# A change to a kernel

A Trainium2 kernel in raw Bass. Each change is traced through the code before it is run; then its result is given, and at the end why.

## The inputs

From the reference program:

~~~python
kernel_name = 'mk_decoder_preln_d1_seqx_r4_06ee3f'
~~~

The reference program's inputs, by name, type and shape:

~~~text
x: float32 [2, 1024, 256]
ctx_1024: float32 [2, 77, 256]
mask_BxS2_ik0: int32 [2, 77]
L0_attn_W_in: float32 [256, 4096]
L0_attn_b_in: float32 [4096]
L0_attn_W_out: float32 [1024, 256]
L0_attn_b_out: float32 [256]
L0_xattn_Wq: float32 [256, 256]
L0_xattn_bq: float32 [256]
L0_xattn_Wk: float32 [256, 256]
L0_xattn_bk: float32 [256]
L0_xattn_Wv: float32 [256, 256]
L0_xattn_bv: float32 [256]
L0_xattn_Wo: float32 [256, 256]
L0_xattn_bo: float32 [256]
L0_ffn_gate_w: float32 [8, 256]
L0_ffn_rms_w: float32 [256]
L0_ffn_W1: float32 [8, 704, 256]
L0_ffn_W2: float32 [8, 704, 256]
L0_ffn_W3: float32 [8, 256, 704]
~~~

## The kernel

This version passes the check below. Parts that the changes do not touch are left out, as marked.

~~~python
from contextlib import ExitStack
import concourse.bass as bass
from concourse import mybir
ALU = mybir.AluOpType
ACT = mybir.ActivationFunctionType
AX = mybir.AxisListType
F32 = mybir.dt.float32
F32R = mybir.dt.float32r
U32 = mybir.dt.uint32
P = 128
B, T, D = 2, 1024, 256
H, DH = 16, 64
DC = D // P
NT = B * T // P
SB = T // P
HALF = T // 2
G = B * H
PAIRS = G // 2
EPS_D, EPS_LN, EPS_RMS = 1e-4, 1e-5, 1e-6
XH, XD = 16, D // 16
KC = 77
HPB = 4
HPC = XH // DC
LOGITS = ((0, 0, 0, 6), (1, 0, 6, 2), (1, 2, 8, 4), (2, 0, 12, 4))
LBANKS = ((0, 0, 6), (1, 6, 6), (2, 12, 4))
E, DE = 8, 704
NC = -(-DE // P)
DEH = DE // 2
ET = 2 * NT + E
NEG = -1e9
C_ID, C_SEL, C_SCALE, C_ONE, C_LO, C_HM, C_IOTA, C_UNIT, C_W = 0, 128, 192, 193, 194, 195, 203, 211, 212
R_TRI, R_ONES, R_POS, R_TILE, R_STEP, R_EXCL, R_SIGN, R_TOK = 0, P, 2 * P, 3 * P, 3 * P + ET, 3 * P + ET + NT, 3 * P + ET + NT + 9 * E, 3 * P + ET + NT + 10 * E
R_W = R_TOK + NT
def constants(np):
    c = np.zeros((P, C_W), np.float32)
    c[:, C_ID:C_ID + P] = np.eye(P)
    c[0:64, C_SEL:C_SEL + 2] = 0.25
    c[64:128, C_SEL + 34:C_SEL + 36] = 1.0
    c[0:64, C_SCALE] = -2.0
    c[64:128, C_SCALE] = 1.0
    c[[66, 67, 96, 97], C_ONE] = 1.0
    c[[65, 99], C_LO] = -1.0
    c[np.arange(P), C_HM + np.arange(P) // XD] = 1.0
    c[:, C_IOTA:C_IOTA + E] = np.arange(E)
    c[:, C_UNIT] = 1.0
    return c
def router_constants(np):
    c = np.zeros((P, R_W), np.float32)
    c[:, R_TRI:R_TRI + P] = np.triu(np.ones((P, P)), 1)
    c[:, R_ONES:R_ONES + P] = 1.0
    c[:, R_POS:R_POS + P] = np.arange(P)
    c[:, R_TILE:R_TILE + ET] = np.arange(ET)
    c[:, R_STEP:R_STEP + NT] = np.arange(NT) * P
    c[:, R_STEP] = -1.0
    c[:, R_EXCL:R_EXCL + 9 * E] = np.tril(np.ones((9, E)), -1).reshape(-1)
    c[:, R_SIGN:R_SIGN + E - 1] = [(-1) ** k for k in range(E - 1)]
    c[:, R_TOK:R_TOK + NT] = np.arange(P)[:, None] + P * np.arange(NT)
    return c
def program(nc, x, ctx_t, mask, w_in, b_in, w_out, w_x, b_cols, rows_in, gate_w, w1, w2, w3, consts, r_consts, out):
    with ExitStack() as ctx:
        def sb(name, shape, dt=F32):
            return ctx.enter_context(nc.sbuf_tensor(name, shape, dt))
        def psum(name, shape, dt=F32):
            return ctx.enter_context(nc.psum_tensor(name, shape, dt))
        def sem(name):
            return ctx.enter_context(nc.semaphore(name))
        ps_s = psum("ps_s", [P, 2, T])
        ps_o = psum("ps_o", [P, T])
        ps_p = psum("ps_p", [P, T])
        h_t = nc.dram_tensor("h_t", [PAIRS, P, T], F32, kind="Internal").ap()
        y_rows = nc.dram_tensor("y_rows", [NT * P, D], F32, kind="Internal").ap()
        o_rows = nc.dram_tensor("o_rows", [ET * P, D], F32, kind="Internal").ap()
# ... lines 73 to 84 left out
        qk = sb("qk", [P, T])
# ... lines 86 to 90 left out
        norms = sb("norms", [P, T])
        norms_hi = sb("norms_hi", [P, T], F32R)
        vg = sb("vg", [P, 2, T])
        v_aug = sb("v_aug", [P, 2, SB, P])
# ... lines 95 to 104 left out
        brow = sb("brow", [P, 4, D])
# ... lines 106 to 138 left out
        room_at = [0]
        def take(n):
            room_at[0] += n
            return room[:, room_at[0] - n:room_at[0]]
        x_sb = take(NT * D).rearrange("p (n d) -> p n d", d=D)
# ... lines 144 to 152 left out
        s_up = rinv[:, 0:DE]
        o_sb = norms[:, 0:2 * D].rearrange("p (s d) -> p s d", s=2)
        x_first = wts[:, 1, 0:4, :].rearrange("p a (b d) -> p (a b) d", d=D)
        zeros = wts[:, 1, 4:4 + E * D // T, :].rearrange("p a (b d) -> p (a b) d", d=D)
        room_at[0] = tile_at
        w_o = take(H // 2 * D).rearrange("p (q n) -> p q n", n=D)
        rc = take(R_W)
        assert room_at[0] <= w_at
        room_at[0] = tile_at
        a17 = take((NT + 1) * E).rearrange("p (n e) -> p n e", e=E)
        over = take(E * NT).rearrange("p (e n) -> p e n", e=E)
        nt_e = take(E)
        ex_t = take(9 * E).rearrange("p (k e) -> p k e", e=E)
        starts = take(9)
        st128 = take(E)
        past = take(ET * (E - 1)).rearrange("p (i e) -> p i e", e=E - 1)
        tab_f = take(2 * ET + 10)
        base = take(NT * E).rearrange("p (n e) -> p n e", e=E)
        pick = take(NT * E).rearrange("p (n e) -> p n e", e=E)
        slot_f = take(2 * NT)
        hl_f = take(4 * NT)
        assert room_at[0] <= tile_at + H // 2 * D
        oh_lo = [v.rearrange("p a b t -> p (a b t)").rearrange("p (n s) -> p n s", s=P) if k == 0 else
                 v.rearrange("p a t -> p (a t)").rearrange("p (n s) -> p n s", s=P)
                 for k, v in enumerate((v_aug[:], vg[:]))]
        oh_hi = [v[:, 0:NT * ET].rearrange("p (n e) -> p n e", e=ET) for v in (norms, qk)]
        o_tok = room[:, w_at:w_at + 2 * NT * D].rearrange("p (k n d) -> p k n d", k=2, n=NT)
        pairs_i = sb("pairs_i", [P, 1], mybir.dt.int32)
        slot_n = sb("slot_n", [P, 2 * NT], U32)
        tab_i = sb("tab_i", [P, 2 * ET + 10], mybir.dt.int32)
        slot_i = sb("slot_i", [P, 2 * NT], U32)
        hl_i = sb("hl_i", [P, 4 * NT], U32)
        tok_i = sb("tok_i", [P, ET], U32)
        tok_now = sb("tok_now", [P, 2], U32)
        names = ("x_in", "c_in", "stats_ok", "aggr_ok", "std_ok", "rstd_ok", "xn_ok", "tr_ok", "xnt_ok",
# ... lines 188 to 200 left out
        S_ = type("Sems", (), s)
# ... lines 202 to 204 left out
        def rs_rows(par):
            return slice(64, 128) if par == 0 else slice(0, 64)
        def v_rows(par):
            return slice(0, 64) if par == 0 else slice(64, 128)
        @block.sync
        def _(sp):
# ... lines 211 to 219 left out
            for k in range(4):
                sp.dma_start(brow[:, k], rows_in[k:k + 1].partition_broadcast(P)).then_inc(S_.c_in, 16)
            sp.dma_start(mask_i[:], mask.partition_broadcast(P)).then_inc(S_.c_in, 16)
            sp.dma_start(gate_sb[:], gate_w.rearrange("(c p) e -> p c e", p=P)).then_inc(S_.c_in, 16)
            def load_head(g, col):
                if not (isinstance(g, int) and g == 0):
                    sp.wait_ge(S_.ws_ok, 2 * g)
                src = w_in.rearrange("(c p) n -> p c n", p=P)[:, :, bass.ds(col, 4 * DH)]
                sp.dma_start(w_raw[:], src).then_inc(S_.w_in, 16)
            def store_pair(p):
                sp.wait_ge(S_.x_in, 16)
                sp.wait_ge(S_.h_ok, 2 * p + 2)
                sp.dma_start(h_t[bass.ds(p, 1)].rearrange("a p t -> p (a t)"), h_pair[:]).then_inc(S_.h_out, 16)
            load_head(0, 0)
            sp.wait_ge(S_.zero_ok, 1)
# ... lines 235 to 239 left out
                with sp.Fori(max(p0, 2), p0 + H // 2) as p:
                    for par in range(2):
                        load_head(2 * p + par, ((p - p0) * 2 + par) * 4 * DH)
                    store_pair(p - 2)
            store_pair(PAIRS - 2)
            sp.wait_ge(S_.av_done, G - 1)
            sp.dma_start(x_sb, x.rearrange("b (n p) d -> p (b n) d", p=P)).then_inc(S_.x2_in, 16)
            sp.dma_start(rc, r_consts).then_inc(S_.rc_in, 16)
            sp.dma_start(w_o, w_out.rearrange("(q p) n -> p q n", p=P)).then_inc(S_.wo_in, 16)
            store_pair(PAIRS - 1)
            sp.wait_ge(S_.h_out, 16 * PAIRS)
            def load_tile(i):
                src = h_t.rearrange("(b q) p t -> b p q t", b=B)[bass.ds((i >> 3) & 1, 1), :, :, bass.ds((i & 7) * P, P)]
                sp.dma_start(h_tile, src.rearrange("b p q t -> p (b q) t")).then_inc(S_.ht_in, 16)
            def store_rows(i):
                sp.wait_ge(S_.x_in, 16)
                sp.wait_ge(S_.y_ok, i + 1)
                sp.dma_start(y_rows[bass.ds(i * P, P)], y_n).then_inc(S_.yr_out, 16)
            def load_expert(e, slot):
                for k, w in enumerate((w1, w2)):
                    sp.dma_start(w12[:, slot, k], w[bass.ds(e, 1)].rearrange("e (c p) n -> p (e c) n", p=P)).then_inc(S_.e_in, 16)
                sp.dma_start(w3_sb[:, slot, 0:NC - 1], w3[bass.ds(e, 1), 0:(NC - 1) * P].rearrange(
                    "e (n p) d -> p (e n) d", p=P)).then_inc(S_.e_in, 16)
                sp.dma_start(w3_sb[0:DE - (NC - 1) * P, slot, NC - 1], w3[bass.ds(e, 1), (NC - 1) * P:DE].rearrange(
                    "e p d -> p (e d)")).then_inc(S_.e_in, 16)
            load_tile(0)
            load_expert(0, 0)
            sp.wait_ge(S_.e_in, 64)
            load_expert(1, 1)
            for i in range(1, 4):
                sp.wait_ge(S_.y_mm, i)
                load_tile(i)
            with sp.Fori(4, NT) as i:
                store_rows(i - 4)
                sp.wait_ge(S_.x_in, 16)
                sp.wait_ge(S_.y_mm, i)
                load_tile(i)
            for i in range(NT - 4, NT):
                store_rows(i)
            sp.wait_ge(S_.tab_ok, 1)
            with sp.Fori(1, E // 2) as e2:
                for slot in range(2):
# ... lines 282 to 286 left out
            for k in range(4):
                t = slice(k * NT // 4, (k + 1) * NT // 4)
                sp.wait_ge(S_.acc_ok, k + 1)
                sp.dma_start(out.rearrange("b (n p) d -> p (b n) d", p=P)[:, t], x_sb[:, t]).then_inc(S_.done, 16)
            sp.wait_ge(S_.done, 64)
        @block.tensor
        def _(pe):
# ... lines 294 to 325 left out
            def project_qk(g, p, par, first):
                pe.wait_ge(S_.ws_ok, 2 * g + 2)
                if not first:
                    pe.wait_ge(S_.v_ok, g - 1)
                project(g, p, par, 0)
            def square_norms(g):
                pe.wait_ge(S_.qk_ok, g + 1)
                pe.wait_ge(S_.sq_ok, g + 1)
                for th in range(2):
                    mm = pe.matmul(ps_p[64:128, th * HALF:(th + 1) * HALF], cst[:, C_SEL:C_SEL + 64],
                                   qk_sq[:, th * HALF:(th + 1) * HALF], start=True, stop=True)
                mm.then_inc(S_.norm_mm, 1)
            def project_vg(g, p, par, last):
                if last:
                    pe.wait_ge(S_.v_ok, g)
                else:
                    pe.wait_ge(S_.norms_ok, g + 2)
                project(g, p, par, 1)
            def turn_v(g, par):
                pe.wait_ge(S_.c_in, 256)
                pe.wait_ge(S_.vg_ok, g + 1)
                for b in range(SB):
                    mm = pe.transpose(ps_p[:, b * DH:(b + 1) * DH], vg[0:64, par, b * P:(b + 1) * P],
                                      cst[0:64, C_ID:C_ID + 64])
                mm.then_inc(S_.v_turned, 1)
# ... lines 351 to 375 left out
            def head(g, p, par, n, last=False):
                for b in range(SB):
                    distances(g, b, n == 0)
                    if b == 1 and not last:
                        project_qk(g + 1, p + par, 1 - par, n == 0)
                    if n >= 1 and 2 <= b <= 5:
                        values(g - 1, 1 - par, b - 2, n == 1)
                    if b == 3 and not last:
                        square_norms(g + 1)
                    if b == 4:
                        project_vg(g, p, par, last)
                if n >= 1:
                    values(g - 1, 1 - par, 4, False)
                turn_v(g, par)
                for b in range(5, SB):
                    if n >= 1:
                        values(g - 1, 1 - par, b, False)
# ... lines 393 to 425 left out
            def query(i):
                pe.wait_ge(S_.xnt2_ok, i + 1)
                for c in range(DC):
                    for cc in range(DC):
                        mm = pe.matmul(bank_b[:, c * P:(c + 1) * P], w_x_sb[:, 0, cc, c * P:(c + 1) * P], xn2_t[:, cc, :],
                                       start=cc == 0, stop=cc == DC - 1)
                mm.then_inc(S_.q_mm, 1)
# ... lines 433 to 444 left out
            def turn_p(i, k, n):
                if k == 0:
                    pe.wait_ge(S_.exp_ok, i + 1)
                if n >= 1 or k >= 2:
                    pe.wait_ge((S_.pta_ok, S_.ptd_ok)[k % 2], 2 * i + k // 2)
                for j in range(HPB):
                    mm = pe.transpose(ps_p[0:KC, (k % 2) * HALF + j * P:(k % 2) * HALF + (j + 1) * P], lg[:, HPB * k + j, :], ident)
                mm.then_inc(S_.pt_mm, 1)
# ... lines 453 to 461 left out
            def turn_o(i):
                pe.wait_ge(S_.o_ok, i + 1)
                for c in range(DC):
                    mm = pe.transpose(bank_x[:, c * P:(c + 1) * P], o_x.rearrange("p h d -> p (h d)")[:, c * P:(c + 1) * P], ident)
                mm.then_inc(S_.ot_mm, 1)
            def x_out(i):
                pe.wait_ge(S_.ot_ok, i + 1)
                for c in range(DC):
                    mm = pe.matmul(bank_x[:, 0:D], o_t[:, c, :], w_x_sb[:, 3, c, :], start=c == 0, stop=c == DC - 1)
                mm.then_inc(S_.out_mm, 1)
            def turn_y(i, queries):
                pe.wait_ge(S_.y_ok, i + 1)
                if queries:
                    pe.wait_ge(S_.qt_ok, i + 3)
                for c in range(DC):
                    mm = pe.transpose(bank_b[:, c * P:(c + 1) * P], y_n[:, c * P:(c + 1) * P], ident)
                mm.then_inc(S_.yt_mm, 1)
            def gates(i):
                pe.wait_ge(S_.yt_ok, i + 1)
                for c in range(DC):
                    mm = pe.matmul(bank_b[:, 0:E], y_tile[:, c, :], gate_sb[:, c, :], start=c == 0, stop=c == DC - 1)
                mm.then_inc(S_.gl_mm, 1)
            def step(t, n, s1=True, s2=True, s3=True, s4=True):
                if s3:
                    turn_p(t - 2, 0, n - 2)
                    turn_p(t - 2, 1, n - 2)
                if s2:
                    turn_x(t - 1, n - 1)
                if s3:
                    turn_p(t - 2, 2, n - 2)
                    turn_p(t - 2, 3, n - 2)
                if s2:
                    query(t - 1)
                    logits(t - 1, n - 1)
                if s3:
                    x_values(t - 2, n - 2)
                if s1:
                    attn_out(t, 0, n)
                if s4:
                    turn_y(t - 3, s2)
                if s3:
                    turn_o(t - 2)
                if s1:
                    attn_out(t, 1, n)
                if s4:
                    gates(t - 3)
                if s3:
                    x_out(t - 2)
            for t in range(4):
                step(t, t, s2=t >= 1, s3=t >= 2, s4=t >= 3)
            with pe.Fori(4, NT) as t:
                step(t, 4)
            for t in range(NT, NT + 3):
                step(t, 4, s1=False, s2=t <= NT, s3=t <= NT + 1)
            pe.wait_ge(S_.rc_in, 16)
            pe.wait_ge(S_.a_ok, 1)
            pe.wait_ge(S_.l_ok, NT)
            rank = ps_s[:, 0, 0:(NT + 1) * E]
            a_flat = a17.rearrange("p n e -> p (n e)")
            pe.matmul(rank, rc[:, R_TRI:R_TRI + P], a_flat, start=True, stop=True)
            for j in range(1, NT + 1):
                mm = pe.matmul(rank[:, j * E:], rc[:, R_ONES:R_ONES + P], a_flat[:, 0:(NT + 1 - j) * E], start=False,
                               stop=True, skip_group_check=True)
            mm.then_inc(S_.rank_mm, 1)
            pe.wait_ge(S_.oh2_ok, 1)
            for r in range(2 * NT):
                mm = pe.matmul(ps_s[:, 0, 512:512 + ET], oh_lo[r // NT][:, r % NT], oh_hi[r // NT][:, r % NT], start=r == 0, stop=r == 2 * NT - 1)
            mm.then_inc(S_.tok_mm, 1)
            def turn_in(i, par, k):
                pe.wait_ge((S_.yg_even, S_.yg_odd)[par], 16 * (k + 1))
                if not (isinstance(i, int) and i == 0):
                    pe.wait_ge(S_.ytt_ok, i)
                for c in range(DC):
                    mm = pe.transpose(ps_o[:, c * P:(c + 1) * P], y_in[:, par, c * P:(c + 1) * P], ident)
                mm.then_inc(S_.yt2_mm, 1)
            def up_gate(i, par, j, slot, lead):
                if not lead:
                    pe.wait_ge(S_.hm_ok, 2 * i + j - 1)
                for k in range(2):
                    for c in range(DC):
                        mm = pe.matmul(ps_s[:, k, j * HALF:j * HALF + DEH], y_tt[:, par, c],
                                       w12[:, bass.ds(slot, 1), k, c, j * DEH:(j + 1) * DEH], start=c == 0, stop=c == DC - 1)
                mm.then_inc(S_.ug_mm, 1)
# ... lines 545 to 567 left out
            def slot_of(i):
                return pe.value_load(tab_i[0:1, bass.ds(ET + i, 1)], min_val=0, max_val=1)
            def expert_tile(i, par, k, n, last=False):
                slot = slot_of(i)
                count = pe.value_load(tab_i[0:1, bass.ds(i, 1)], min_val=64, max_val=64 * E)
# ... lines 573 to 596 left out
        def _(dve):
# ... lines 598 to 625 left out
            def head_of(p, par):
                return (p & (H // 2 - 1)) * 2 + par
            def copy_qk(g, p, par, first):
                dve.wait_ge(S_.qk_proj, g + 1)
                if not first:
                    dve.wait_ge(S_.hi2_ok, 2 * g)
                dve.tensor_scalar(qk[:], ps_p[:], b_qk[:, bass.ds(head_of(p, par), 1)], cst[:, C_SCALE:C_SCALE + 1],
                                  ALU.add, ALU.mult).then_inc(S_.qk_ok, 1)
# ... lines 634 to 642 left out
            def copy_norms(g):
                dve.wait_ge(S_.norm_mm, g + 1)
                dve.tensor_scalar(norms[64:128], ps_p[64:128], cst[64:128, C_ONE:C_ONE + 1], None,
                                  ALU.add).then_inc(S_.norms_ok, 1)
                dve.wait_ge(S_.norms_ok, g + 1)
                dve.tensor_copy(norms_hi[64:128], norms[64:128]).then_inc(S_.norms_hi_ok, 1)
            def low_norms(g):
                dve.wait_ge(S_.norms_hi_ok, g + 1)
                dve.scalar_tensor_tensor(out=qb[64:96], in0=norms_hi[64:96].bitcast(F32), scalar=cst[64:96, C_LO:C_LO + 1],
                                         in1=norms[64:96], op0=ALU.mult, op1=ALU.add)
                dve.scalar_tensor_tensor(out=kb[64:96], in0=norms_hi[96:128].bitcast(F32), scalar=cst[96:128, C_LO:C_LO + 1],
                                         in1=norms[96:128], op0=ALU.mult, op1=ALU.add).then_inc(S_.split_ok, 1)
            def copy_vg(g, p, par, n):
                dve.wait_ge(S_.vg_proj, g + 1)
                if n >= 2:
                    dve.wait_ge(S_.gr_ok, g - 1)
                dve.tensor_scalar(vg[:, par], ps_p[:], b_vg[:, bass.ds(head_of(p, par), 1)], None, ALU.add).then_inc(S_.vg_ok, 1)
            def copy_v(g, par):
                dve.wait_ge(S_.v_turned, g + 1)
                dve.tensor_copy(v_aug[:, par, :, v_rows(par)],
                                ps_p[:, 0:SB * DH].rearrange("p (b d) -> p b d", d=DH)).then_inc(S_.v_ok, 1)
            def copy_values(g):
                dve.wait_ge(S_.av_done, g + 1)
                dve.tensor_copy(o_raw[:], ps_o[:]).then_inc(S_.oraw_ok, 1)
            def guard(g, par, b):
                dve.wait_ge(S_.s_ready, 8 * g + b + 1)
                dve.tensor_scalar(wts[:, par, b, :], ps_s[:, b % 2, :], 0.0, None, ALU.max).then_inc(S_.max_ok, 1)
            def gate(g, p, par, first):
                dve.wait_ge(S_.gr_ok, g + 1)
                if par == 0 and not first:
                    dve.wait_ge(S_.h_out, 16 * p)
                dve.tensor_tensor(h_pair[v_rows(par)], o_raw[v_rows(par)], g_r[64:128], ALU.mult).then_inc(S_.h_ok, 1)
            def head(g, p, par, n, last=False):
                if n >= 2:
                    copy_values(g - 2)
                for b in range(SB):
                    guard(g, par, b)
                    if b == 1 and not last:
                        copy_qk(g + 1, p + par, 1 - par, False)
                    if b == 3 and not last:
                        copy_norms(g + 1)
                    if b == 4:
                        copy_vg(g, p, par, n)
                        if n >= 2:
                            gate(g - 2, p - 1, par, False if not isinstance(p, int) else p == 1)
                if not last:
                    split(g + 1, False)
                    low_norms(g + 1)
                copy_v(g, par)
# ... lines 692 to 713 left out
            dve.wait_ge(S_.zero_out, 16)
            head(1, 0, 1, 1)
            head(2, 1, 0, 2)
            head(3, 1, 1, 2)
            with dve.Fori(2, PAIRS - 1) as p:
                head(2 * p, p, 0, 2)
                head(2 * p + 1, p, 1, 2)
            head(G - 2, PAIRS - 1, 0, 2)
            head(G - 1, PAIRS - 1, 1, 2, last=True)
            for par in range(2):
                dve.wait_ge(S_.h_ok, G - 2 + par)
                copy_values(G - 2 + par)
                gate(G - 2 + par, PAIRS - 1, par, False)
            bank_a, bank_b, bank_x = ps_o[:, 0:512], ps_o[:, 512:1024], ps_s[:, 1, 512:1024]
            def xt(i):
                return x_sb[:, bass.ds(i, 1), :].rearrange("p a d -> p (a d)")
            def residual(i, n):
                dve.wait_ge(S_.y_mm, i + 1)
                if n == 0:
                    dve.wait_ge(S_.xb_ok, 1)
                else:
                    dve.wait_ge(S_.x1b_ok, i)
                dve.tensor_tensor(x1s[:], xt(i), bank_a[:, 0:D], ALU.add).then_inc(S_.x1_ok, 1)
                dve.wait_ge(S_.x1_ok, i + 1)
                dve.bn_stats(st2[:, 0, :], x1s[:]).then_inc(S_.st_ok, 1)
                dve.wait_ge(S_.xb_ok, 1)
                if n >= 1:
                    dve.wait_ge(S_.r1_ok, i)
                dve.wait_ge(S_.st_ok, i + 1)
                dve.bn_aggr(mv2[:, 0, :], st2[:, 0, :]).then_inc(S_.mv_ok, 1)
            def norm_x(i, n):
                dve.wait_ge(S_.r1_ok, i + 1)
                dve.wait_ge(S_.mv_ok, i + 1)
                if n >= 1:
                    dve.wait_ge(S_.xt_mm, i)
                dve.tensor_scalar(xn2, x1s[:], mv2[:, 0, 0:1], r2[:, 0:1], ALU.subtract, ALU.mult).then_inc(S_.xn2_ok, 1)
            def copy_xt(i):
                dve.wait_ge(S_.xt_mm, i + 1)
                dve.tensor_copy(xn2_t.rearrange("p c t -> p (c t)"), bank_b[:, 0:D]).then_inc(S_.xnt2_ok, 1)
            def copy_q(i):
                dve.wait_ge(S_.q_mm, i + 1)
                for c in range(DC):
                    q = dve.tensor_scalar(q_t[:, c], bank_b[:, c * P:(c + 1) * P], b_qk_x[:, c:c + 1], XD ** -0.5, ALU.add, ALU.mult)
                q.then_inc(S_.qt_ok, 1)
# ... lines 758 to 772 left out
            def probs_t(i, k, n):
                dve.wait_ge(S_.pt_mm, 4 * i + k + 1)
                if n >= 1:
                    dve.wait_ge(S_.avx_mm, i)
                dve.tensor_copy(p_t[:, HPB * k:HPB * (k + 1), :].rearrange("p h t -> p (h t)"),
                                ps_p[0:KC, HALF:2 * HALF]).then_inc(S_.ptd_ok, 1)
            def divide(i):
                dve.wait_ge(S_.avx_mm, i + 1)
                av = bank_x[:, 0:XH * (XD + 1)].rearrange("p (h d) -> p h d", d=XD + 1)
                dve.reciprocal(den[:], av[:, :, XD]).then_inc(S_.den_ok, 1)
                dve.wait_ge(S_.den_ok, i + 1)
                dve.tensor_tensor(o_x, av[:, :, 0:XD], den[:].unsqueeze(2).broadcast_to([P, XH, XD]), ALU.mult).then_inc(S_.o_ok, 1)
            def copy_o(i):
                dve.wait_ge(S_.ot_mm, i + 1)
                dve.tensor_copy(o_t.rearrange("p c t -> p (c t)"), bank_x[:, 0:D]).then_inc(S_.ot_ok, 1)
# ... lines 788 to 795 left out
            def moments2(i):
                dve.wait_ge(S_.xb_ok, 1)
                dve.wait_ge(S_.st2_ok, i + 1)
                dve.bn_aggr(mv2[:, 1, :], st2[:, 1, :]).then_inc(S_.mv2_ok, 1)
            def norm_x2(i, n):
                dve.wait_ge(S_.r2_ok, i + 1)
                if n >= 1:
                    dve.wait_ge(S_.base_ok, i)
                dve.tensor_scalar(xin, x2s[:], mv2[:, 1, 0:1], r2[:, 1:2], ALU.subtract, ALU.mult).then_inc(S_.xin_ok, 1)
            def expert_in(i, n):
                dve.wait_ge(S_.r3_ok, i + 1)
                if n >= 1:
                    dve.wait_ge(S_.yr_out, 16 * i)
                dve.scalar_tensor_tensor(out=y_n, in0=xin, scalar=r2[:, 2:3], in1=brow[:, 3], op0=ALU.mult,
                                         op1=ALU.mult).then_inc(S_.y_ok, 1)
            def copy_y(i):
                dve.wait_ge(S_.yt_mm, i + 1)
                dve.tensor_copy(y_tile.rearrange("p c t -> p (c t)"), bank_b[:, 0:D]).then_inc(S_.yt_ok, 1)
            def copy_gates(i):
                dve.wait_ge(S_.gl_mm, i + 1)
                dve.tensor_copy(gl[:, bass.ds(i, 1), :].rearrange("p a e -> p (a e)"), bank_b[:, 0:E]).then_inc(S_.gl_ok, 1)
            def step(t, n, s1=True, s2=True, s3=True, s4=True):
                if s3:
                    probs_t(t - 2, 1, n - 2)
                if s2:
                    copy_xt(t - 1)
                if s4:
                    norm_x2(t - 3, n - 3)
                if s3:
                    probs_t(t - 2, 3, n - 2)
                if s2:
                    copy_q(t - 1)
                if s4:
                    expert_in(t - 3, n - 3)
                if s2:
                    mask_max(t - 1, n - 1)
                if s3:
                    divide(t - 2)
                if s4:
                    copy_y(t - 3)
                if s3:
                    copy_o(t - 2)
                if s1:
                    residual(t, n)
                if s4:
                    copy_gates(t - 3)
                if s3:
                    residual2(t - 2, n - 2)
                if s1:
                    norm_x(t, n)
                if s3:
                    moments2(t - 2)
            for t in range(4):
                step(t, t, s2=t >= 1, s3=t >= 2, s4=t >= 3)
            with dve.Fori(4, NT) as t:
                step(t, 4)
            for t in range(NT, NT + 3):
                step(t, 4, s1=False, s2=t <= NT, s3=t <= NT + 1)
            dve.wait_ge(S_.gl_ok, NT)
            for i in range(NT):
                q = dve.max(top[:, i, :], gl[:, i, :])
            q.then_inc(S_.top_ok, 1)
            dve.wait_ge(S_.top_ok, 1)
            dve.tensor_tensor(pw[:, 0], top[:, :, 1], top[:, :, 0], ALU.subtract).then_inc(S_.dlt_ok, 1)
# ... lines 860 to 864 left out
            dve.wait_ge(S_.pe_ok, 1)
            dve.tensor_scalar(pw[:, 2], pw[:, 1], 1.0, None, ALU.add).then_inc(S_.pw_ok, 1)
            dve.wait_ge(S_.pw_ok, 1)
            dve.reciprocal(pw[:, 3], pw[:, 2]).then_inc(S_.pw_ok, 1)
            dve.wait_ge(S_.pw_ok, 2)
            dve.tensor_tensor(pw[:, 4], pw[:, 3], pw[:, 1], ALU.mult).then_inc(S_.pw_ok, 1)
            dve.wait_ge(S_.topf_ok, 1)
            for k in range(2):
                q = dve.tensor_tensor(w_full[:, k], cst[:, C_IOTA:C_IOTA + E].unsqueeze(1).broadcast_to([P, NT, E]),
                                      top_f[:, :, k:k + 1].broadcast_to([P, NT, E]), ALU.is_equal)
            q.then_inc(S_.oh_ok, 1)
            dve.wait_ge(S_.oh_ok, 1)
            dve.memset(a17[:, NT], 0.0)
            dve.tensor_tensor(a17[:, 0:NT], w_full[:, 0], w_full[:, 1], ALU.add).then_inc(S_.a_ok, 1)
            dve.wait_ge(S_.rc_in, 16)
            dve.wait_ge(S_.rank_mm, 1)
            dve.tensor_tensor(over, ps_s[:, 0, NT * E:(NT + 1) * E].unsqueeze(2).broadcast_to([P, E, NT]),
                              rc[:, R_STEP:R_STEP + NT].unsqueeze(1).broadcast_to([P, E, NT]), ALU.is_gt).then_inc(S_.rt_ok, 1)
            dve.wait_ge(S_.rt_ok, 1)
            dve.tensor_reduce(nt_e, over, AX.X, ALU.add).then_inc(S_.rt_ok, 1)
            dve.wait_ge(S_.rt_ok, 2)
            dve.tensor_tensor(ex_t, nt_e.unsqueeze(1).broadcast_to([P, 9, E]),
                              rc[:, R_EXCL:R_EXCL + 9 * E].rearrange("p (k e) -> p k e", e=E), ALU.mult).then_inc(S_.rt_ok, 1)
            dve.wait_ge(S_.rt_ok, 3)
            dve.tensor_reduce(starts, ex_t, AX.X, ALU.add).then_inc(S_.rt_ok, 1)
            dve.wait_ge(S_.rt_ok, 4)
            dve.tensor_scalar(st128, starts[:, 0:E], float(P), None, ALU.mult).then_inc(S_.rt_ok, 1)
            dve.tensor_tensor(past, rc[:, R_TILE:R_TILE + ET].unsqueeze(2).broadcast_to([P, ET, E - 1]),
                              starts[:, 1:E].unsqueeze(1).broadcast_to([P, ET, E - 1]), ALU.is_ge).then_inc(S_.rt_ok, 1)
            dve.wait_ge(S_.rt_ok, 5)
            dve.tensor_tensor(base, ps_s[:, 0, 0:NT * E].rearrange("p (n e) -> p n e", e=E),
                              st128.unsqueeze(1).broadcast_to([P, NT, E]), ALU.add).then_inc(S_.rt_ok, 1)
            dve.wait_ge(S_.rt_ok, 7)
            dve.tensor_reduce(tab_f[:, 0:ET], past, AX.X, ALU.add).then_inc(S_.rt_ok, 1)
            dve.tensor_tensor(pick, w_full[:, 0], base, ALU.mult).then_inc(S_.rt_ok, 1)
            dve.wait_ge(S_.rt_ok, 9)
            dve.tensor_scalar(tab_f[:, 0:ET], tab_f[:, 0:ET], 1.0, 64.0, ALU.add, ALU.mult)
            dve.tensor_tensor(past, past, rc[:, R_SIGN:R_SIGN + E - 1].unsqueeze(1).broadcast_to([P, ET, E - 1]), ALU.mult)
            dve.tensor_reduce(slot_f[:, 0:NT], pick, AX.X, ALU.add).then_inc(S_.rt_ok, 1)
            dve.wait_ge(S_.rt_ok, 10)
            dve.tensor_reduce(tab_f[:, ET:2 * ET], past, AX.X, ALU.add)
            dve.tensor_copy(tab_f[:, 2 * ET:2 * ET + 9], starts)
            dve.tensor_scalar(tab_f[:, 2 * ET + 9:], starts[:, E:E + 1], -3.0, None, ALU.add)
            dve.tensor_tensor(pick, w_full[:, 1], base, ALU.mult).then_inc(S_.rt_ok, 1)
            dve.wait_ge(S_.rt_ok, 11)
            dve.tensor_reduce(slot_f[:, NT:], pick, AX.X, ALU.add).then_inc(S_.rt_ok, 1)
            dve.tensor_copy(tab_i[:], tab_f).then_inc(S_.rt_ok, 1)
            dve.wait_ge(S_.rt_ok, 13)
            dve.tensor_scalar(pairs_i[:], tab_i[:, 2 * ET + 9:], 1, None, ALU.logical_shift_right).then_inc(S_.tab_ok, 1)
            dve.tensor_copy(slot_i[:], slot_f).then_inc(S_.slot_ok, 1)
            dve.wait_ge(S_.slot_ok, 1)
            dve.tensor_scalar(hl_i[:, 0:2 * NT], slot_i[:], P.bit_length() - 1, None, ALU.logical_shift_right)
            dve.tensor_scalar(hl_i[:, 2 * NT:], slot_i[:], P - 1, None, ALU.bitwise_and).then_inc(S_.hl_ok, 1)
            dve.wait_ge(S_.hl_ok, 1)
            dve.tensor_copy(hl_f, hl_i[:]).then_inc(S_.hl_ok, 1)
            dve.wait_ge(S_.hl_ok, 2)
            for k in range(2):
                q = dve.tensor_tensor(oh_hi[k], rc[:, R_TILE:R_TILE + ET].unsqueeze(1).broadcast_to([P, NT, ET]),
                                      hl_f[:, k * NT:(k + 1) * NT].unsqueeze(2).broadcast_to([P, NT, ET]), ALU.is_equal)
            q.then_inc(S_.hl_ok, 1)
            for k in range(2):
                dve.tensor_tensor(oh_lo[k], rc[:, R_POS:R_POS + P].unsqueeze(1).broadcast_to([P, NT, P]),
                                  hl_f[:, (2 + k) * NT:(3 + k) * NT].unsqueeze(2).broadcast_to([P, NT, P]), ALU.is_equal)
            dve.wait_ge(S_.hl_ok, 3)
            for k in range(2):
                q = dve.tensor_tensor(oh_hi[k], oh_hi[k], rc[:, R_TOK:R_TOK + NT].unsqueeze(2).broadcast_to([P, NT, ET]), ALU.mult)
            q.then_inc(S_.oh2_ok, 1)
            dve.wait_ge(S_.tok_mm, 1)
            dve.tensor_copy(tok_i[:], ps_s[:, 0, 512:512 + ET]).then_inc(S_.tok_ok, 1)
            def copy_in(i, par, n):
                dve.wait_ge(S_.yt2_mm, i + 1)
                if n >= 2:
                    dve.wait_ge(S_.ug_mm, 2 * i - 2)
                dve.tensor_copy(y_tt[:, par].rearrange("p c t -> p (c t)"), ps_o[:, 0:D]).then_inc(S_.ytt_ok, 1)
            def gated(i, par, j, n):
                dve.wait_ge(S_.silu_ok, 2 * i + j + 1)
                if j == 0 and n >= 2:
                    dve.wait_ge(S_.th_b, i - 1)
                t = slice(j * DEH, (j + 1) * DEH)
                dve.tensor_tensor(h_sb[:, par, t], s_up[:, t], ps_s[:, 1, j * HALF:j * HALF + DEH], ALU.mult).then_inc(S_.hm_ok, 1)
            def copy_h(i, par, n):
                dve.wait_ge(S_.th_b, i + 1)
                if n >= 2:
                    dve.wait_ge(S_.w3_mm, i - 1)
                m = DE - (NC - 1) * P
                dve.tensor_copy(h_tt[:, par, 4], ps_p[:, 4 * P:5 * P])
                dve.tensor_copy(h_tt[0:m, par, 5], ps_p[0:m, 5 * P:6 * P]).then_inc(S_.htd_ok, 1)
            def expert_tile(i, par, n, last=False):
                gated(i, par, 0, n)
                if n >= 1:
                    copy_h(i - 1, 1 - par, n - 1)
                gated(i, par, 1, n)
                if not last:
                    copy_in(i + 1, 1 - par, n + 1)
# ... lines 959 to 996 left out
            def chunk(par, c):
                return wts[:, par, 2 * c:2 * c + 2, :].rearrange("p b t -> p (b t)")
            def rows(g, par, first):
                act.wait_ge(S_.oraw_ok, g + 1)
                if not first:
                    act.wait_ge(S_.gr_ok, g)
                act.activation(rinv[64:128], o_raw[rs_rows(par)], ACT.Ln, bias=eps_d[rs_rows(par), 0:1]).then_inc(S_.rln_ok, 1)
                act.wait_ge(S_.rln_ok, g + 1)
                act.activation(rinv[64:128], rinv[64:128], ACT.Exp, scale=-1.0).then_inc(S_.r_ok, 1)
            def head(g, par, n):
                for c in range(4):
                    act.wait_ge(S_.max_ok, 8 * g + 2 * c + 2)
                    act.activation(chunk(par, c), chunk(par, c), ACT.Sqrt).then_inc(S_.sqrt_ok, 1)
                act.preload_act_table_set("natural_log_exp_and_others")
                def ln(c):
                    act.wait_ge(S_.sqrt_ok, 4 * g + c + 1)
                    act.activation(chunk(par, c), chunk(par, c), ACT.Ln, bias=eps_d[:, 0:1]).then_inc(S_.ln_ok, 1)
                def exp(c):
                    act.wait_ge(S_.ln_ok, 4 * g + c + 1)
                    act.activation(chunk(par, c), chunk(par, c), ACT.Exp, scale=-2.0).then_inc(S_.w_ok, 1)
                ln(0)
                for c in range(4):
                    if c < 3:
                        ln(c + 1)
                    if n >= 1 and c == 3:
                        rows(g - 1, 1 - par, n == 1)
                    exp(c)
                if n >= 1 and 3 == 4:
                    rows(g - 1, 1 - par, n == 1)
# ... lines 1026 to 1031 left out
            def probs_t(i, k, n):
                act.wait_ge(S_.pt_mm, 4 * i + k + 1)
                if n >= 1:
                    act.wait_ge(S_.avx_mm, i)
                act.activation(p_t[:, HPB * k:HPB * (k + 1), :].rearrange("p h t -> p (h t)"), ps_p[0:KC, 0:HALF],
                               ACT.Copy).then_inc(S_.pta_ok, 1)
            def rstd_of(i, src, dst, scale, eps, logged, ready):
                act.activation(dst, src, ACT.Ln, bias=eps[:, 0:1], scale=scale).then_inc(logged, 1)
                act.wait_ge(logged, i + 1)
                act.activation(dst, dst, ACT.Exp, scale=-0.5).then_inc(ready, 1)
            def step(t, n, s1=True, s2=True, s3=True, s4=True):
                if s3:
                    probs_t(t - 2, 0, n - 2)
                if s4:
                    i = t - 3
                    act.wait_ge(S_.mv2_ok, i + 1)
                    if n >= 4:
                        act.wait_ge(S_.xin_ok, i)
                    rstd_of(i, mv2[:, 1, 1:2], r2[:, 1:2], 1.0, eps_ln, S_.lr2, S_.r2_ok)
                if s3:
                    probs_t(t - 2, 2, n - 2)
                if s4:
                    act.wait_ge(S_.xin_ok, i + 1)
                    if n >= 4:
                        act.wait_ge(S_.y_ok, i)
                    act.activation(sq_junk, xin, ACT.Square, accum_out=r2[:, 3:4]).then_inc(S_.ms_ok, 1)
                    act.wait_ge(S_.ms_ok, i + 1)
                    rstd_of(i, r2[:, 3:4], r2[:, 2:3], 1.0 / D, eps_rms, S_.lr3, S_.r3_ok)
                if s2:
                    act.wait_ge(S_.sub_ok, t)
                    act.activation(lg, lg, ACT.Exp).then_inc(S_.exp_ok, 1)
                if s1:
                    act.wait_ge(S_.mv_ok, t + 1)
                    if n >= 1:
                        act.wait_ge(S_.xn2_ok, t)
                    rstd_of(t, mv2[:, 0, 1:2], r2[:, 0:1], 1.0, eps_ln, S_.lr1, S_.r1_ok)
# ... lines 1068 to 1075 left out
            def silu(i, j, n):
                act.wait_ge(S_.ug_mm, 2 * i + j + 1)
                if n >= 1:
                    act.wait_ge(S_.hm_ok, 2 * i + j - 1)
                act.activation(s_up[:, j * DEH:(j + 1) * DEH], ps_s[:, 0, j * HALF:j * HALF + DEH],
                               ACT.Silu).then_inc(S_.silu_ok, 1)
            def copy_h(i, par, n):
                act.wait_ge(S_.th_a, i + 1)
                if n >= 2:
                    act.wait_ge(S_.w3_mm, i - 1)
                act.activation(h_tt[:, par, 0:4].rearrange("p n t -> p (n t)"), ps_p[:, 0:4 * P], ACT.Copy).then_inc(S_.hta_ok, 1)
            def copy_out(i, par, k, n):
                act.wait_ge(S_.w3_mm, i + 1)
                if n >= 2:
                    act.wait_ge((S_.os_even, S_.os_odd)[par], 16 * k)
                act.activation(o_sb[:, par], ps_o[:, HALF:HALF + D], ACT.Copy).then_inc(S_.o_ok2, 1)
            def expert_tile(i, par, k, n):
                silu(i, 0, n)
                if n >= 1:
                    copy_h(i - 1, 1 - par, n - 1)
                silu(i, 1, n)
                if n >= 1:
                    copy_out(i - 1, 1 - par, k if par else k - 1, n - 1)
# ... lines 1099 to 1110 left out
        def _(pool):
            unit = cst[:, C_UNIT:C_UNIT + 1].broadcast_to([P, T])
            def split_w(g, par, before, n):
# ... lines 1114 to 1118 left out
                raw, hi, lo = (w.rearrange("p c n -> p (c n)") for w in (w_raw[:], w_hi[:, par], w_lo[:, par]))
                pool.tensor_tensor(hi, raw, unit[:, 0:DC * 4 * DH], ALU.mult).then_inc(S_.ws_ok, 1)
                pool.wait_ge(S_.ws_ok, 2 * g + 1)
                pool.tensor_tensor(lo, raw, hi.bitcast(F32), ALU.subtract).then_inc(S_.ws_ok, 1)
            def squares(g, first, before):
                pool.wait_ge(S_.qk_ok, g + 1)
                pool.wait_ge(*before)
                if not first:
                    pool.wait_ge(S_.norm_mm, g)
                pool.tensor_tensor(qk_sq[:], qk[:], qk[:], ALU.mult).then_inc(S_.sq_ok, 1)
            def gate_rows(g, par, first, before):
                pool.wait_ge(*before)
                pool.wait_ge(S_.r_ok, g + 1)
                if not first:
                    pool.wait_ge(S_.h_ok, g)
                pool.tensor_tensor(g_r[64:128], vg[64:128, par], rinv[64:128], ALU.mult).then_inc(S_.gr_ok, 1)
            def high(g, first, before):
                pool.wait_ge(*before)
                if not first:
                    pool.wait_ge(S_.s_ready, 8 * g)
                pool.tensor_tensor(qb[0:64], qk[0:64], unit[0:64], ALU.mult).then_inc(S_.hi2_ok, 1)
                pool.wait_ge(S_.hi2_ok, 2 * g + 1)
                pool.tensor_tensor(ka[0:64], qk[64:128], unit[64:128], ALU.mult).then_inc(S_.hi2_ok, 1)
            def head(g, par, n):
                squares(g + 1, False, (S_.hi2_ok, 2 * g + 2))
                if n >= 2:
                    gate_rows(g - 2, par, n == 2, (S_.sq_ok, g + 2))
                split_w(g + 2, par, (S_.gr_ok, g - 1) if n >= 2 else (S_.sq_ok, g + 2), 2)
                high(g + 1, False, (S_.ws_ok, 2 * g + 6))
# ... lines 1148 to 1154 left out
            with pool.Fori(2, PAIRS - 1) as p:
                for par in range(2):
                    head(2 * p + par, par, 4)
            squares(G - 1, False, (S_.hi2_ok, 2 * G - 2))
            gate_rows(G - 4, 0, False, (S_.sq_ok, G))
            high(G - 1, False, (S_.gr_ok, G - 3))
            gate_rows(G - 3, 1, False, (S_.hi2_ok, 2 * G))
            gate_rows(G - 2, 0, False, (S_.gr_ok, G - 2))
            gate_rows(G - 1, 1, False, (S_.gr_ok, G - 1))
            pool.wait_ge(S_.x2_in, 16)
            pool.wait_ge(S_.gr_ok, G)
            pool.tensor_tensor(x_sb, x_sb, brow[:, 0:1].broadcast_to([P, NT, D]), ALU.add).then_inc(S_.xb_ok, 1)
            def step(t, s1=True, s2=True, s4=True):
                if s4:
                    i = t - 3
                    x2 = x_sb[:, bass.ds(i, 1), :].rearrange("p a d -> p (a d)")
                    pool.wait_ge(S_.xin_ok, i + 1)
                    pool.tensor_tensor(x2, x2s[:], xin, ALU.add).then_inc(S_.base_ok, 1)
                if s2:
                    pool.wait_ge(S_.lmax_ok, t)
                    pool.tensor_tensor(lg, lg, lmax[:].unsqueeze(2).broadcast_to([P, XH, KC]), ALU.subtract).then_inc(S_.sub_ok, 1)
                if s1:
                    x1 = x_sb[:, bass.ds(t, 1), :].rearrange("p a d -> p (a d)")
                    pool.wait_ge(S_.xn2_ok, t + 1)
                    pool.tensor_tensor(x1, x1s[:], brow[:, 2], ALU.add).then_inc(S_.x1b_ok, 1)
            for t in range(4):
                step(t, s2=t >= 1, s4=t >= 3)
            with pool.Fori(4, NT) as t:
                step(t)
            for t in range(NT, NT + 3):
                step(t, s1=False, s2=t <= NT)
            def fetch(k, par, n):
                i = 2 * k + par
                q = (S_.yg_even, S_.yg_odd)[par]
                now = (S_.now_even, S_.now_odd)[par] if n else S_.now_first
                pool.wait_ge(S_.tok_ok, 1)
                if n >= 1:
                    pool.wait_ge(q, 16 * k)
                    pool.wait_ge(S_.yt2_mm, i - 1)
                pool.tensor_copy(tok_now[:, par:par + 1], tok_i[:, bass.ds(i, 1)]).then_inc(now, 1)
                pool.wait_ge(S_.slot_ok, 1)
                pool.wait_ge(now, k if n else par + 1)
                pool.indirect_dma_start(out=y_in[:, par], out_offset=None, in_=y_rows,
                                        in_offset=bass.IndirectOffsetOnAxis(ap=tok_now[:, par:par + 1], axis=0)).then_inc(q, 16)
            def store(k, par):
                i = 2 * k + par
                pool.wait_ge(S_.x_in, 16)
                pool.wait_ge(S_.o_ok2, i + 1)
                pool.dma_start(o_rows[bass.ds(i * P, P)], o_sb[:, par]).then_inc((S_.os_even, S_.os_odd)[par], 16)
# ... lines 1204 to 1221 left out
def kernel(x, ctx_1024, mask_BxS2_ik0, L0_attn_W_in, L0_attn_b_in, L0_attn_W_out, L0_attn_b_out,
# ... lines 1223 to 1247 left out
    args = [nc.dram_tensor(f"in_{n}", v.shape, mybir.dt.from_np(v.dtype), kind="ExternalInput").ap() for n, v in laid_out.items()]
    out = nc.dram_tensor("out_y", (B, T, D), F32, kind="ExternalOutput").ap()
# ... lines 1250 to 1253 left out
~~~

## The check

Each version is built for the chip and then run in the instruction-level simulator with its race detector on. The run must end, and the outputs must be finite and agree with the reference within bounds. A version can fail by a data race, a semaphore race, a deadlock, NaN or inf, wrong values, a read of memory that it has not written, or a refusal by the build. The simulator fills memory that was never written with NaN and refuses most reads of bytes that still belong to an earlier tile. The race detector takes semaphore waits and drains, with what follows from them, as order. Queue order serves between TensorE's matmuls and transposes, except in the row-tile case below; on another engine it does not order a compute instruction's write after an earlier compute instruction's read, whatever the distance. It also counts as data races, when nothing orders them, two engines on one PSUM bank and 32-partition quadrant, reads included; two matmuls from different row tiles of one tiling mode into one bank and quadrant; and two Pool instructions in which different Q7 cores both read or both write the same 16 partitions, the cores being counted from each operand's start partition. A wait on an engine's compute instruction covers its earlier compute instructions. Most reads of SBUF or PSUM bytes last written under another tensor's name are refused, padding included.

## Change 1, to the kernel above

~~~diff
--- before.py
+++ after.py
@@ -246,8 +246,6 @@
             sp.dma_start(x_sb, x.rearrange("b (n p) d -> p (b n) d", p=P)).then_inc(S_.x2_in, 16)
             sp.dma_start(rc, r_consts).then_inc(S_.rc_in, 16)
             sp.dma_start(w_o, w_out.rearrange("(q p) n -> p q n", p=P)).then_inc(S_.wo_in, 16)
-            store_pair(PAIRS - 1)
-            sp.wait_ge(S_.h_out, 16 * PAIRS)
             def load_tile(i):
                 src = h_t.rearrange("(b q) p t -> b p q t", b=B)[bass.ds((i >> 3) & 1, 1), :, :, bass.ds((i & 7) * P, P)]
                 sp.dma_start(h_tile, src.rearrange("b p q t -> p (b q) t")).then_inc(S_.ht_in, 16)
@@ -262,13 +260,19 @@
                     "e (n p) d -> p (e n) d", p=P)).then_inc(S_.e_in, 16)
                 sp.dma_start(w3_sb[0:DE - (NC - 1) * P, slot, NC - 1], w3[bass.ds(e, 1), (NC - 1) * P:DE].rearrange(
                     "e p d -> p (e d)")).then_inc(S_.e_in, 16)
+            sp.wait_ge(S_.split_ok, G)
+            sp.wait_ge(S_.sq_ok, G)
+            sp.wait_ge(S_.hi2_ok, 2 * G)
+            sp.wait_ge(S_.h_out, 16 * PAIRS // B)
             load_tile(0)
+            store_pair(PAIRS - 1)
             load_expert(0, 0)
             sp.wait_ge(S_.e_in, 64)
             load_expert(1, 1)
             for i in range(1, 4):
                 sp.wait_ge(S_.y_mm, i)
                 load_tile(i)
+            sp.wait_ge(S_.h_out, 16 * PAIRS)
             with sp.Fori(4, NT) as i:
                 store_rows(i - 4)
                 sp.wait_ge(S_.x_in, 16)
@@ -720,10 +724,13 @@
                 head(2 * p + 1, p, 1, 2)
             head(G - 2, PAIRS - 1, 0, 2)
             head(G - 1, PAIRS - 1, 1, 2, last=True)
-            for par in range(2):
-                dve.wait_ge(S_.h_ok, G - 2 + par)
-                copy_values(G - 2 + par)
-                gate(G - 2 + par, PAIRS - 1, par, False)
+            dve.wait_ge(S_.h_ok, G - 2)
+            copy_values(G - 2)
+            gate(G - 2, PAIRS - 1, 0, False)
+            dve.wait_ge(S_.x2_in, 16)
+            dve.tensor_tensor(x_sb, x_sb, brow[:, 0:1].broadcast_to([P, NT, D]), ALU.add).then_inc(S_.xb_ok, 1)
+            dve.wait_ge(S_.h_ok, G - 1)
+            copy_values(G - 1)
             bank_a, bank_b, bank_x = ps_o[:, 0:512], ps_o[:, 512:1024], ps_s[:, 1, 512:1024]
             def xt(i):
                 return x_sb[:, bass.ds(i, 1), :].rearrange("p a d -> p (a d)")
@@ -847,6 +854,8 @@
                     moments2(t - 2)
             for t in range(4):
                 step(t, t, s2=t >= 1, s3=t >= 2, s4=t >= 3)
+                if t == 0:
+                    gate(G - 1, PAIRS - 1, 1, False)
             with dve.Fori(4, NT) as t:
                 step(t, 4)
             for t in range(NT, NT + 3):
@@ -1161,9 +1170,7 @@
             gate_rows(G - 3, 1, False, (S_.hi2_ok, 2 * G))
             gate_rows(G - 2, 0, False, (S_.gr_ok, G - 2))
             gate_rows(G - 1, 1, False, (S_.gr_ok, G - 1))
-            pool.wait_ge(S_.x2_in, 16)
             pool.wait_ge(S_.gr_ok, G)
-            pool.tensor_tensor(x_sb, x_sb, brow[:, 0:1].broadcast_to([P, NT, D]), ALU.add).then_inc(S_.xb_ok, 1)
             def step(t, s1=True, s2=True, s4=True):
                 if s4:
                     i = t - 3
~~~

### Trace

1. Hunks in the diff's order.
- SP, first: removes `store_pair(PAIRS - 1)` and the wait for `h_out` at 16 * PAIRS = 256 from ahead of `load_tile(0)`.
- SP, second: waits `split_ok` 32, `sq_ok` 32, `hi2_ok` 64, `h_out` 128. Then `load_tile(0)`, `store_pair(15)`, the experts and tiles 1 to 3. The 256 wait now stands before the Fori.
- DVE tail: `copy_values(30)`, `gate(30)`, then the in-place add on `x_sb` (incrementing `xb_ok`), then `copy_values(31)`, which reads `ps_o`.
- DVE steps: `gate(31)` moves behind `step(0)`.
- Pool: loses its `x2_in` wait and the add; the `gr_ok` 32 wait stays.

2. Is tile 0 in DRAM when it is loaded? `load_tile` selects batch `(i >> 3) & 1`. Tiles 0 to 7 read batch 0, which is pairs 0 to 7, so eight stores and a count of 128. Several stores share `h_out`, so 128 alone could be a mixed count. However, `gate` at par 0 waits `h_out` at 16 * p. `store_pair(14)` waits `h_ok` 30, which follows `gate(28)` with its wait at 224. The first fourteen stores have therefore landed in full before SP reaches the new wait. Tile 8 is loaded in the Fori, behind the 256 wait. Store 15 writes pair 15, disjoint from what tiles 0 to 3 read. No DRAM hazard remains.

3. Does the new order deadlock? `store_pair(15)` waits `h_ok` 32, which comes from `gate(31)` after DVE's `step(0)`. That step holds only `residual(0, 0)` and `norm_x(0, 0)`. `residual` needs `y_mm` 1, hence tile 0, which SP issues before blocking on `h_ok`. It also needs `xb_ok` 1, now given earlier on DVE itself. `norm_x` needs `r1_ok` from ACT, whose earlier `rows(31)` needs `oraw_ok` 32; `copy_values(31)` still stands before `step(0)`. `gate(31)` needs `gr_ok` 32. Pool's `gate_rows(31)` needs `h_ok` 31, which `gate(30)` gives, and `r_ok` 32. The printed dependencies contain no cycle.

4. Is the moved add ordered and legal? `dve.wait_ge(S_.x2_in, 16)` closes the DMA write. The operands are [128, 16, 256] fp32 in SBUF, with `brow[:, 0:1]` broadcast over 16, and VectorE may do this. For `brow`, `turn_v` waits `c_in` 256 and DVE has waited `v_turned`, so the constants are in. The Trainium skill's VectorE page warns that DRAIN does not make a same-engine read after write safe, but `residual` waits `xb_ok` 1 before reading `xt(0)`. Pool's later write of tile t waits `xn2_ok` t + 1, which follows both the add and the residual's read. `xb_ok` has one visible incrementer. This closes.

5. Are `o_raw` and `h_pair` safe around the late gate? `copy_values(31)` waits `h_ok` 31, so `gate(30)` has finished reading `o_raw`. `gate(31)` writes rows 64:128 of `h_pair`; the previous pair's store was waited for by `gate(30)` through `h_out` 240. `store_pair(15)` then waits for both halves. Whether `xn2`, written by `step(0)`, shares bytes with `g_r` or `o_raw` lies in left-out definitions and is not guessed at.

6. What did the removed order give to `h_tile`? Its storage is left out. Loads into `x_sb`, `rc` and `w_o` already happen at `av_done` 31, and the new waits cover the last squares, high parts and low norms. `load_expert(0, 0)` still follows `h_ok` 32; what it loses is only the completion of store 15. No printed overlap is found here.

7. What did the removed order give to PSUM? In the passing code, `ht_in` 16 could arrive only after `h_out` 256. That required `h_ok` 32, and so `gate(31)`, and so `copy_values(31)`. Any TensorE instruction waiting for tile 0 was thereby ordered after DVE's last read of `ps_o`.

8. Which TensorE write used that order? `copy_values` reads `ps_o[:]`, columns 0 to 1023. On DVE, `bank_a` is `ps_o[:, 0:512]`, and `residual` takes the projection from `bank_a[:, 0:D]` after `y_mm`. `attn_out(0, 0, 0)` thus puts its result in columns read by `copy_values(31)`. Its body is partly left out, so an explicit `oraw_ok` 32 wait in it cannot be excluded.

9. Does another changed wait restore the edge? SP's 128 wait is already satisfied before head 31 ends. `split_ok` 32, `sq_ok` 32 and `hi2_ok` 64 all belong to preparation of head 31 and precede its final `copy_values`. `wo_in` follows only `av_done` 31. None says that `oraw_ok` reached 32. `xb_ok` stands before `copy_values(31)` on DVE, so it would not order the read either.

10. How would the two meet? SP can load tile 0 once `av_done` is 31, while TensorE still computes values of head 31. DVE meanwhile runs 4096 fp32 elements per partition in the added `tensor_tensor` before its copy. When TensorE finishes the values it can proceed to tile 0 as soon as `ht_in` is 16, without the copy having ended. TensorE writing bank 0 of `ps_o` beside a VectorE read of the same bank and quadrants is the PSUM collision described by the Trainium skill's PSUM page, and it is also a write after read without order. An unseen TensorE wait, such as one for `oraw_ok` 32, would close it.

11. Do the later banks have the same gap? `turn_x(0)` needs `xn2_ok`, which follows `copy_values(31)` in DVE's order and waits, so `bank_b` closes. `ps_s` and `ps_p` were last read by `guard` and `copy_v`, before this tail.

12. Weighing. The DRAM split, the semaphore counts and the relocated add hold. The leading suspicion is `attn_out(0, 0, 0)` against `copy_values(31)` on `ps_o`, since the diff removes the visible order and adds no TensorE wait. It is not certain, because `attn_out` is not shown in full. The forecast is a data race in PSUM, with a substantial chance that an unseen wait lets the version pass.

Verdict before the run: it fails with a data race (chance of passing: 46 in 100).

### Result

The version failed with a data race.

~~~text
RaceCondition: Serialization hazard (Vector (DVE) instruction with SBUF inputs in different quadrants then Vector (DVE) read through the second SBUF read interface): the earlier instruction is DVE instruction #744 and engine DVE is only synchronized with DVE instructions through #743 when the current instruction issues; the earlier instruction's two SBUF tensor inputs start in different quadrants (groups of 32 partitions), the current one has two SBUF tensor inputs or may run in a two-port perf mode (trn2: and reads a quadrant of the earlier one's second input), and the engine does not wait until it is empty before any instruction after the earlier one, the current one included: it can hang.
Earlier instruction:
I-3300 : DVE TensorTensor wait:S[h_out]>=240 out=[dt.float32@h_pair_set:[[1024, 64], [1, 1024]]] in=[dt.float32@o_raw_set:[[1024, 64], [1, 1024]], dt.float32@g_r_set+65536:[[1024, 64], [1, 1024]]] op=AluOpType.mult  update:S[h_ok]++1
Current instruction:
I-3302 : DVE TensorTensor wait:S[x2_in]>=16 out=[dt.float32@wts_set:[[16384, 128], [1, 4096]]] in=[dt.float32@wts_set:[[16384, 128], [1, 4096]], dt.float32@brow_set:[[1024, 128], [0, 16], [1, 256]]] op=AluOpType.add  update:S[xb_ok]++1
~~~

## Trying a fix

The message pairs #744, `gate(30)` (I-3300, `h_out` 240), with the added `x_sb` add (I-3302, `x2_in` 16). At par 0, `gate` reads `o_raw[0:64]` and `g_r[64:128]`, starting in quadrants 0 and 2. The add reads `x_sb` and `brow` through all quadrants, including the second input's. Before the change, `h_ok` 31 was awaited directly after that gate; the change put the add ahead of this wait. A repair must await the gate's own increment before the add: 30 earlier gates plus this one make 31. `gate(31)` starts both inputs in quadrant 2, so it lacks the slip. Step 8's `ps_o` gap likely remains as well, `attn_out` being left out; an `oraw_ok` 32 wait before TensorE's steps supplies that lost order without delaying the load.

~~~diff
--- before.py
+++ after.py
@@ -512,4 +512,5 @@
                 if s3:
                     x_out(t - 2)
+            pe.wait_ge(S_.oraw_ok, G)
             for t in range(4):
                 step(t, t, s2=t >= 1, s3=t >= 2, s4=t >= 3)
@@ -728,7 +729,7 @@
             copy_values(G - 2)
             gate(G - 2, PAIRS - 1, 0, False)
+            dve.wait_ge(S_.h_ok, G - 1)
             dve.wait_ge(S_.x2_in, 16)
             dve.tensor_tensor(x_sb, x_sb, brow[:, 0:1].broadcast_to([P, NT, D]), ALU.add).then_inc(S_.xb_ok, 1)
-            dve.wait_ge(S_.h_ok, G - 1)
             copy_values(G - 1)
             bank_a, bank_b, bank_x = ps_o[:, 0:512], ps_o[:, 512:1024], ps_s[:, 1, 512:1024]
~~~

The add now issues only after `gate(30)` has completed, and `copy_values(31)` still follows that wait. TensorE waits until `ps_o` has been read. Neither wait closes a cycle: `gate(30)` needs store 14 and `gr_ok` 31, and `copy_values(31)` needs values that TensorE issued before its new wait. The main risk is hidden storage: bytes of `g_r`, `o_raw` or `h_pair` reused by step 0 or the expert loads before the late gate and store finish. Chance of passing: 72 in 100.

The patched version passed the check.

The run confirms that both waits together pass; the patched version was not run on a chip. Moving the `h_ok` 31 wait cures the fault and gives up only the add's overlap with the end of `gate(30)`. The `oraw_ok` 32 wait rests on a guess at the left-out `attn_out`: no run tested it alone or showed a race on `ps_o`, so it may be redundant. The try's sentence that a repair "must await the gate's own increment" is too strict: an explicit DRAIN between the two, or a held instruction after the gate and no later than the add, would also meet the rule. No other printed place needs the first mend.

## Why change 1 failed

The rule is the hang clause of the Trainium skill's VectorE page: behind an instruction whose two SBUF tensor inputs start in different quadrants, a wait on it, an explicit DRAIN or a held instruction must come no later than the next read of its second input's quadrants through the second interface. The reading instruction may itself be the held one. The add is not held: its operands start in quadrant 0, like the gate's first input and output. By that clause, a model that no vendor document describes, a chip can hang here too.

The trace in hindsight. Right outcome, wrong cause: the trace blamed `copy_values(31)` against `attn_out` on `ps_o`; the message names two DVE instructions.

Step 4 is false in "This closes." It checked the add's data and never its DVE neighbour, `gate(30)`. Step 12 repeats the error in saying that "the relocated add" holds.

Step 9 is false in "`wo_in` follows only `av_done` 31": SP has also passed `store_pair(PAIRS - 2)`, so `h_ok` 30. That still does not order `copy_values(31)`.

Steps 8 and 10 rest on the left-out `attn_out`. The patched version waits for `oraw_ok` 32 before TensorE's steps, so its pass does not tell whether a left-out line already gave that order. Step 11 guesses at `turn_x`. The printed lines do not settle the doubts on `xn2` and `h_tile` bytes.

To carry over. When a VectorE instruction is moved next to one whose two SBUF inputs start in different quadrants, check each later instruction that reads its second input's quadrants through the second interface. A wait on the earlier instruction or an explicit DRAIN must stand between the two, or some instruction after the earlier one, the reader included, must be held.
